# A change to a kernel

A Trainium2 kernel in raw Bass. Each change is traced through the code before it is run; then its result is given, and at the end why.

## The inputs

From the reference program:

~~~python
kernel_name = 'mk_perceiver_d2_seqx_r4_5b85a5'
~~~

The reference program's inputs, by name, type and shape:

~~~text
x: float32 [64, 64, 256]
ctx_1024: float32 [64, 256, 256]
mask_BxS2_ik0: int32 [64, 256]
L0_xattn_Wq: float32 [256, 256]
L0_xattn_bq: float32 [256]
L0_xattn_Wk: float32 [256, 256]
L0_xattn_bk: float32 [256]
L0_xattn_Wv: float32 [256, 256]
L0_xattn_bv: float32 [256]
L0_xattn_Wo: float32 [256, 256]
L0_xattn_bo: float32 [256]
L0_attn_context: float32 [2, 512, 192]
L0_attn_Wq: float32 [256, 1024]
L0_attn_Wk: float32 [192, 1024]
L0_attn_Wv: float32 [192, 1024]
L0_attn_Wout: float32 [1024, 256]
L0_attn_bout: float32 [256]
L0_ffn_ew: float32 [6, 3]
L0_ffn_act_w: float32 [6]
L0_ffn_We: float32 [20, 256, 256]
L0_ffn_be: float32 [20, 256]
L0_ffn_Wq: float32 [6, 256, 256]
L0_ffn_Wk: float32 [6, 256, 256]
L0_ffn_Wv: float32 [6, 256, 256]
L0_ffn_Wo: float32 [6, 256, 256]
L0_ffn_ln_g: float32 [256]
L0_ffn_ln_b: float32 [256]
L1_attn_A: float32 [16]
L1_attn_W_b: float32 [16, 256]
L1_attn_b_b: float32 [16]
L1_attn_W_c: float32 [256, 16]
L1_attn_b_c: float32 [256]
L1_attn_D: float32 [256]
L1_attn_W_t: float32 [1, 256]
L1_attn_b_t: float32 [1]
L1_attn_W_o: float32 [256, 256]
L1_attn_b_o: float32 [256]
L1_ffn_W_fc: float32 [1024, 256]
L1_ffn_b_fc: float32 [1024]
L1_ffn_A_fc: float32 [16, 256]
L1_ffn_B_fc: float32 [1024, 16]
L1_ffn_W_proj: float32 [256, 1024]
L1_ffn_b_proj: float32 [256]
L1_ffn_A_proj: float32 [16, 1024]
L1_ffn_B_proj: float32 [256, 16]
~~~

## The kernel

This version passes the check below. Parts that the changes do not touch are left out, as marked.

~~~python
from contextlib import ExitStack
import concourse.bass as bass
from concourse import mybir
F32 = mybir.dt.float32
I32 = mybir.dt.int32
ALU = mybir.AluOpType
ACT = mybir.ActivationFunctionType
AX = mybir.AxisListType
RMAX = bass.bass_isa.ReduceOp.max
P = 128
B, S, D = 64, 64, 256
TOK = B * S
CTX = 256
DH = D // P
BLK = 512
SUB = BLK // P
NBLK = TOK // BLK
LN_EPS = 1e-5
CELL_EPS = 1e-6
def rows(start, size):
    return bass.ds(start, size)
# ... lines 22 to 25 left out
    def sb(self, name, shape, dt=F32):
        return self.ctx.enter_context(self.nc.sbuf_tensor(f"{self.stage}_{name}", shape, dt))
    def ps(self, name, shape):
        return self.ctx.enter_context(self.nc.psum_tensor(f"{self.stage}_{name}", shape, F32))
    def sem(self, name):
        self.sems.append(self.nc.alloc_semaphore(f"{self.stage}_{name}"))
        return self.sems[-1]
# ... lines 33 to 52 left out
    def __init__(self, mem, const, bank_pair, name="", eps="eps"):
        self.ident, self.mhalf, self.eps = const["ident"], const["mhalf"], const[eps]
# ... lines 55 to 66 left out
        self.turned = mem.sem(name + "turned")
# ... lines 68 to 111 left out
def block_rows(x):
    return x.rearrange("(s p) d -> p s d", p=P)
def stage_masked_attention(nc, mem, const, x_in, ctx_in, mask_in, W_q, b_q, W_k, b_k, W_v, b_v, W_o, b_o, x_out):
    HEADS, DIM = 16, 16
    HALF_HEADS = P // DIM
    PAIRS = HEADS // 2
    KT = CTX // P
    UNITS = TOK // P
    STEPS = PAIRS
    PER_BATCH = STEPS // 2
    ROW, ROWS = 4, 2 * DIM
    GROUPS = 2 * DH
    SCALE = DIM ** -0.5
    SHUT = 1e20 * SCALE
    HI, LO = 0, 1
    PASSES = ((HI, HI), (HI, LO), (LO, HI))
    F32R = mybir.dt.float32r
    ident, mhalf = const["ident"], const["mhalf"]
# ... lines 130 to 152 left out
    xnT = mem.sb("xnT", [P, DH, P])
    w_kv = mem.sb("w_kv", [P, 2, 2, DH, D], F32R)
    ctxT = mem.sb("ctxT", [P, 2, DH, 2 * CTX], F32R)
    qT = mem.sb("qT", [P, 2, DH, 2, S], F32R)
# ... lines 157 to 159 left out
    prob = mem.sb("prob", [P, 2, PAIRS, CTX])
    row_min = mem.sb("row_min", [P, 2, PAIRS])
    ones = mem.sb("ones", [P, ROWS])
    probT = mem.sb("probT", [P, PER_BATCH, 2, KT, P])
    parity = mem.sb("parity", [P, 2])
    o_sb = mem.sb("o", [P, 2, DH, 2, S])
    oT = mem.sb("oT", [P, DH, P])
# ... lines 167 to 170 left out
    w_lo = mem.sem("w_lo")
# ... lines 172 to 186 left out
    q_hi = mem.sem("q_hi")
# ... lines 188 to 196 left out
    exp_done = mem.sem("exp_done")
    turn_ready = mem.sem("turn_ready")
# ... lines 199 to 201 left out
    inv_ready = mem.sem("inv_ready")
# ... lines 203 to 206 left out
    y_ready = mem.sem("y_ready")
    y_stored = [mem.sem(f"y_stored{i}") for i in range(2)]
    block = mem.block()
    W_LOADS = 8
    Q, K, V, O = range(4)
# ... lines 212 to 325 left out
    def _(pe):
# ... lines 327 to 396 left out
        def turn_probs(u, t):
            g = u * STEPS + t
            b, s = t // PER_BATCH, t % PER_BATCH
            pe.wait_ge(exp_done, g + 1)
            if t > 0 or positive(u):
                pe.wait_ge(turn_copied, g)
            for i in range(2):
                for kt in range(KT):
                    mm = pe.transpose(turn[:, (i * KT + kt) * P:(i * KT + kt + 1) * P], prob[:, b, s * 2 + i, kt * P:(kt + 1) * P], ident[:, :])
            mm.then_inc(turn_ready, 1)
        def attend(u, k, j):
# ... lines 408 to 413 left out
            for what in (VALUE, SUM):
                at = (what * DH + hf) * P
# ... lines 416 to 478 left out
    def _(act):
# ... lines 480 to 495 left out
        def copy_q(v_):
# ... lines 497 to 499 left out
            for oh in range(DH):
                ins = act.activation(qT[:, HI, oh].rearrange("p b q -> p (b q)"), ring[1][:, oh * P:(oh + 1) * P], ACT.Identity, bias=bias[:, Q, oh:oh + 1])
# ... lines 502 to 508 left out
        def exp(u, t):
            b, s = t // PER_BATCH, t % PER_BATCH
            act.wait_ge(min_found, u * STEPS + t + 1)
            for i in range(2):
                p = s * 2 + i
                ins = act.activation(prob[:, b, p, :], prob[:, b, p, :], ACT.Exp, bias=row_min[:, b, p:p + 1], scale=-1.0)
            ins.then_inc(exp_done, 1)
# ... lines 516 to 520 left out
        def store(u, k):
            act.wait_ge(y_ready, u + 1)
            act.dma_start(x_out[rows(u * P, P), :], x_res[:, k, :]).then_inc(y_stored[k], 16)
# ... lines 524 to 569 left out
        for k in range(2):
            act.wait_ge(y_stored[k], 16 * (UNITS // 2))
    @block.vector
    def _(dve):
# ... lines 574 to 581 left out
        def find_min(u, k, t):
            g = u * STEPS + t
            b, s = t // PER_BATCH, t % PER_BATCH
            if s == 0:
                if b == 0:
                    dve.wait_ge(shut_ready, u + 1)
                if positive(u):
                    dve.wait_ge(turn_ready, (u - 1) * STEPS + (b + 1) * PER_BATCH)
                dve.wait_ge(score_ready, u * 2 + b + 1)
                dve.memset(score_cell[:, :], 0.0)
            for i in range(2):
                p = s * 2 + i
                ins = dve.tensor_tensor_reduce(prob[:, b, p, :], score[p % ROW][:, p // ROW * CTX:(p // ROW + 1) * CTX],
                                               shut[:, k, b].rearrange("p t r -> p (t r)"), 1.0, 3.4e38, ALU.add, ALU.min,
                                               row_min[:, b, p:p + 1])
            ins.then_inc(min_found, 1)
        def copy_turned(u, t):
            dve.wait_ge(turn_ready, u * STEPS + t + 1)
            if t >= PER_BATCH or positive(u):
                dve.wait_ge(heads_ready, u * GROUPS + t // 2 - 1)
            dve.tensor_copy(probT[:, t % PER_BATCH].rearrange("p i k q -> p (i k q)"), turn[:, :]).then_inc(turn_copied, 1)
        def low(dst, src, hi):
            return dve.tensor_tensor(dst, src, hi.bitcast(F32), ALU.subtract)
        def low_biased(dst, src, b, hi):
            return dve.scalar_tensor_tensor(dst, src, b, hi.bitcast(F32), ALU.add, ALU.subtract)
        def q_lo(v_):
            dve.wait_ge(q_hi, v_ + 1)
            for oh in range(DH):
                lo, hi = (qT[:, part, oh].rearrange("p b q -> p (b q)") for part in (LO, HI))
                ins = low_biased(lo, ring[1][:, oh * P:(oh + 1) * P], bias[:, Q, oh:oh + 1], hi)
            ins.then_inc(q_copied, 1)
        def k_lo(v_, k, oh):
            dve.wait_ge(k_hi, v_ * DH + oh + 1)
            low_biased(kT[:, k, LO, oh, :], ring[oh][:, :], bias[:, K, oh:oh + 1], kT[:, k, HI, oh, :]).then_inc(k_copied, 1)
        def ctx_lo(v_, h):
            dve.wait_ge(ctx_hi, v_ * DH + h + 1)
            low(ctxT[:, LO, h, :], ring[h][:, :], ctxT[:, HI, h, :]).then_inc(in_copied, 1)
        def pick(u, b):
# ... lines 620 to 623 left out
            for what in (VALUE, SUM):
                ins = dve.tensor_scalar(o_sb[:, what, :, b, :], src[:, what, :, 0, :], parity[:, 0:1], None, ALU.mult)
            ins.then_inc(o_picked, 1)
            dve.wait_ge(o_picked, u * 4 + b * 2 + 1)
            for what in (VALUE, SUM):
                ins = dve.scalar_tensor_tensor(o_sb[:, what, :, b, :], src[:, what, :, 1, :], parity[:, 1:2], o_sb[:, what, :, b, :],
                                               ALU.mult, ALU.add)
            ins.then_inc(o_picked, 1)
        def invert(u):
            dve.wait_ge(o_picked, (u + 1) * 4)
            sums = o_sb[:, SUM].rearrange("p h b q -> p (h b q)")
            dve.reciprocal(sums, sums).then_inc(inv_ready, 1)
        def finish(u, k):
            dve.wait_ge(bias_added, u + 1)
            dve.wait_ge(y_mm, u + 2)
            dve.tensor_tensor(x_res[:, k, :], ring[0][:, 0:D], x_res[:, k, :], ALU.add).then_inc(y_ready, 1)
# ... lines 640 to 668 left out
        dve.tensor_reduce(parity[:, :], head_mask[:, :].rearrange("p (r o) -> p o r", o=2), AX.X, ALU.add).then_inc(prep_step, 1)
# ... lines 670 to 672 left out
        low(w_kv[:, :, LO].rearrange(merge), wT[:, K:V + 1].rearrange(merge), w_kv[:, :, HI].rearrange(merge)).then_inc(w_lo, 1)
        for h in range(DH):
            ctx_lo(0, h)
        dve.tensor_copy(oT[:, :, :], bias[:, V, :].unsqueeze(2).to_broadcast([P, DH, P])).then_inc(prep_step, 1)
        q_lo(0)
        dve.wait_ge(y_mm, 1)
        dve.tensor_tensor(out_bias[:, :], heads[:, 0:D], out_bias[:, :], ALU.add).then_inc(prep_step, 1)
# ... lines 680 to 689 left out
def stage_wide_attention(nc, mem, const, x_in, context, W_q, W_k, W_v, W_out, b_out, x_out):
    CD = context.shape[2]
    KEYS = context.shape[0] * context.shape[1]
    HEADS, DIM = W_q.shape[1] // P, P
    KB = KEYS // P
    CP, CT = CD // 2, 2
    SHARP = 1.5 * DIM ** -0.5
    HALF = BLK // 2
    UNITS = HEADS * NBLK
    POOL_BIASES = NBLK - SUB
    FIRST_QUERY, FIRST_SCORES = 2, (4, 5)
    W_LOADS = 4 * 16
    KV = 4
# ... lines 703 to 713 stand in the diff
    out_bias = mem.sb("out_bias", [P, D])
    w_qo = mem.sb("w_qo", [P, 2, 2 * D])
# ... lines 716 to 730 stand in the diff
    mean_var = mem.sb("mean_var", [P, NBLK * SUB, 2])
    var_eps = mem.sb("var_eps", [P, NBLK * SUB])
    neg_mean = mem.sb("neg_mean", [P, NBLK * SUB])
    rstd = mem.sb("rstd", [P, NBLK * SUB])
    shift = mem.sb("shift", [P, NBLK * SUB])
    c_loaded = mem.sem("c_loaded")
# ... lines 737 to 751 left out
    w_lo = mem.sem("w_lo")
    kv_ready = mem.sem("kv_ready")
    kv_hi = mem.sem("kv_hi")
    kv_lo = mem.sem("kv_lo")
    q_ready = mem.sem("q_ready")
    q_hi = mem.sem("q_hi")
    q_lo = mem.sem("q_lo")
    score_ready = mem.sem("score_ready")
    max_found = mem.sem("max_found")
# ... lines 761 to 770 stand in the diff
    y_ready = mem.sem("y_ready")
    y_added = mem.sem("y_added")
    y_stored = mem.sem("y_stored")
    block = mem.block()
    def walk(eng, unit):
        def head(pair, par, last):
            with eng.Fori(0, NBLK // 2 - 1) as i:
                for j in (1, 2):
                    unit(pair, par, i * 2 + j, j % 2, "mid")
# ... lines 780 to 783 left out
        with eng.Fori(0, HEADS // 2 - 1) as pair:
            head(pair, 0, False)
            head(pair, 1, False)
        head(HEADS // 2 - 1, 0, False)
        head(HEADS // 2 - 1, 1, True)
    def head_and_unit(pair, par, n):
        h = pair * 2 + par
        return h, h * NBLK + n
    def kv_dst(par, i, part):
        if i < 2:
            return kT[:, par, part, i * 512:(i + 1) * 512]
# ... lines 795 to 804 stand in the diff
            col = rows((pair * 2 + par) * DIM, DIM)
            for at, w in ((0, W_k), (1, W_v)):
                sp.dma_start(w_kv[:, par, at, :, :], w[:, col].rearrange("(t p) i -> p t i", p=CP)).then_inc(w_loaded[par], 16)
            sp.dma_start(w_qo[:, par, 0:D].rearrange("p (t i) -> p t i", i=DIM),
                         W_q[:, col].rearrange("(t p) i -> p t i", p=P)).then_inc(w_loaded[par], 16)
            sp.dma_start(w_qo[:, par, D:2 * D], W_out[col, :]).then_inc(w_loaded[par], 16)
        sp.dma_start(c_sb, context.rearrange("b m c -> (b m) c").rearrange("(t p) c -> p t c", p=P)).then_inc(c_loaded, 16)
# ... lines 812 to 829 stand in the diff
        def rstd_of(n):
            at = slice(n * SUB, (n + 1) * SUB)
            pool.wait_ge(var_ready, n + 1)
            pool.tensor_scalar(neg_mean[:, at], mean_var[:, at, 0], -1.0, None, ALU.mult).then_inc(var_step, 1)
            pool.tensor_tensor(var_eps[:, at], mean_var[:, at, 1], const["eps"][:, 0:SUB], ALU.add).then_inc(var_step, 1)
            pool.wait_ge(var_step, n * 3 + 2)
            pool.tensor_tensor(rstd[:, at], var_eps[:, at], const["mhalf"][:, 0:SUB], ALU.pow).then_inc(var_step, 1)
            pool.wait_ge(var_step, n * 3 + 3)
            pool.tensor_tensor(shift[:, at], neg_mean[:, at], rstd[:, at], ALU.mult).then_inc(shift_ready, 1)
        def add_bias(n):
# ... lines 840 to 860 stand in the diff
            if i < 2:
                for c in range(CT):
                    mm = pe.matmul(bank, w_kv[:, par, 0, c, :], cT[:, c, i * 512:(i + 1) * 512], start=(c == 0), stop=(c == CT - 1))
            else:
                for k in range(KB // 2):
                    kb = (i - 2) * (KB // 2) + k
                    for c in range(CT):
                        mm = pe.matmul(bank[:, k * DIM:(k + 1) * DIM], cT[:, c, kb * P:(kb + 1) * P], w_kv[:, par, 1, c, :],
                                       start=(c == 0), stop=(c == CT - 1))
            mm.then_inc(kv_ready, 1)
# ... lines 871 to 877 stand in the diff
            for half in range(KEYS // 512):
                for i, (a, b) in enumerate(PASSES):
# ... lines 880 to 903 stand in the diff
        def project_out(half, hf, par):
            pe.wait_ge(o_lo, half + 1)
            for s in range(2):
                for i, (a, b) in enumerate(PASSES):
                    mm = pe.matmul(misc_ps[:, s * D:(s + 1) * D], oT[:, hf, a, s * P:(s + 1) * P], w_qo_split[:, par, b, D:2 * D],
                                   start=(i == 0), stop=(i == 2))
            mm.then_inc(y_ready, 1)
        def unit(pair, par, n, u_par, edge):
            h, u = head_and_unit(pair, par, n)
            g = u * SUB
# ... lines 914 to 924 stand in the diff
                    if s == 2:
                        pe.wait_ge(q_lo, u + 2)
# ... lines 927 to 950 stand in the diff
            for i in range(KEYS // 512):
                for t in range(4):
                    mm = pe.transpose(score[0:CP, c, (i * 4 + t) * P:(i * 4 + t + 1) * P], c_sb[:, i * 4 + t, c * CP:(c + 1) * CP],
                                      ident[:, :])
                mm.then_inc(c_turned, 1)
        pe.wait_ge(c_copied, CT * (KEYS // 512))
        pe.wait_ge(w_loaded[0], W_LOADS)
        for i in range(KV):
            kv(0, i, first_bank(i))
        for n in range(NBLK):
            pe.wait_ge(xn_ready, n + 1)
            for t in range(DH):
                if n:
                    pe.wait_ge(xn_lo, (n - 1) * DH + t + 1)
# ... lines 965 to 983 stand in the diff
            project_out(half, hf, 1)
    @block.scalar
    def _(act):
        def weights_hi(head, par):
# ... lines 988 to 1024 stand in the diff
            act.activation(cT[:, c, at:at + 512], score[0:CP, c, at:at + 512], ACT.Copy).then_inc(c_copied, 1)
        def normalise(n):
            act.wait_ge(shift_ready, n + 1)
            if n >= 2:
                act.wait_ge(xn_turned, (n - 1) * DH)
            for s in range(SUB):
                at = n * SUB + s
                ins = act.activation(xn[:, n % 2, s, :], x_all[:, at, :], ACT.Identity, bias=shift[:, at:at + 1], scale=rstd[:, at:at + 1])
            ins.then_inc(xn_ready, 1)
# ... lines 1034 to 1051 stand in the diff
    @block.vector
    def _(dve):
        def low(dst, src, hi):
            return dve.tensor_tensor(dst, src, hi.bitcast(F32), ALU.subtract)
        def weights_lo(count, par):
            dve.wait_ge(w_hi, count)
# ... lines 1058 to 1105 stand in the diff
                        dve.wait_ge(xn_ready, NBLK)
                    x = x_all[:, (POOL_BIASES + s) * SUB:(POOL_BIASES + s + 1) * SUB, :]
                    dve.tensor_tensor(x, x, out_bias[:, :].unsqueeze(1).to_broadcast([P, SUB, D]), ALU.add).then_inc(bias_added, 1)
            if edge == "first":
                dve.wait_ge(bias_added, NBLK)
        def turned_lo(n):
            for t in range(DH):
                dve.wait_ge(xn_hi, n * DH + t + 1)
                block = slice(n * BLK, (n + 1) * BLK)
                low(xnT[:, LO, t, block], turn_ps[t][:, :], xnT[:, HI, t, block]).then_inc(xn_lo, 1)
        def stats_of(n):
            dve.wait_ge(x_loaded[n], 16)
            for s in range(n * SUB, (n + 1) * SUB):
                ins = dve.bn_stats(stats[:, s, :], x_all[:, s, :])
            ins.then_inc(stats_ready, 1)
            dve.wait_ge(stats_ready, n + 1)
# ... lines 1122 to 1146 stand in the diff
    EDGES = W_e.shape[0]
    ROW = HEADS // DH
    GROUPS = SUB * DH
    SCALE = DIM ** -0.5
    ITER = NBLK // 2
    ident = const["ident"]
    edge, source = [], []
# ... lines 1154 to 1162 left out
    HI, LO = 0, 1
    PASSES = ((HI, HI), (HI, LO), (LO, HI))
    F32R = mybir.dt.float32r
    MAT = DH * D
# ... lines 1167 to 1189 left out
    qT = mem.sb("qT", [P, DH, BLK])
    kT = mem.sb("kT", [P, DH, BLK])
    v = mem.sb("v", [P, 2, SUB, 2, P])
    prob = mem.sb("prob", [P, 2, ROW, BLK])
    row_max = mem.sb("row_max", [P, ROW, GROUPS])
    row_sum = mem.sb("row_sum", [P, ROW, GROUPS])
    inv_sum = mem.sb("inv_sum", [P, ROW, GROUPS])
    probT = mem.sb("probT", [P, ROW, BLK])
    oT = mem.sb("oT", [P, 2, DH, BLK], F32R)
# ... lines 1199 to 1232 left out
    exp_done = mem.sem("exp_done")
    summed = mem.sem("summed")
    inv_ready = mem.sem("inv_ready")
    prob_ready = mem.sem("prob_ready")
    res_ready = mem.sem("res_ready")
    z_step = mem.sem("z_step")
    y_ready = mem.sem("y_ready")
    y_stored = [mem.sem(f"y_stored{i}") for i in range(2)]
# ... lines 1241 to 1248 left out
    def raw_w(c, m):
        buf, at = (raw_places[0], m) if c % 2 == 0 else (raw_places[1 + m // 4], m % 4)
# ... lines 1251 to 1257 left out
    def half(h):
# ... lines 1259 to 1269 left out
    PROJ_ROUND = (2 * NODES - 2) * PROJ_SLOT + 2 * PROJ_LAST
# ... lines 1271 to 1291 left out
    def _(sp):
# ... lines 1293 to 1297 left out
        sp.dma_start(x_ln[:, :, :], block_rows(x_in[0:BLK, :])).then_inc(x_loaded, 16)
# ... lines 1299 to 1333 left out
    def _(pe):
# ... lines 1335 to 1339 left out
        for c in range(NODES):
            raw_here(pe, c)
            for f in range(3):
# ... lines 1343 to 1350 left out
                for oh in range(DH):
                    at = n * DH + oh
# ... lines 1353 to 1402 left out
        def scores(use, proj):
# ... lines 1404 to 1415 left out
        def turn_probs(use, a, r, X):
            pe.wait_ge(prob_ready, a * ROW + r + 1)
            dst = ring_bank(use + T_AT + r, T_AT + r)
            for s in range(SUB):
                mm = pe.transpose(dst[:, s * P:(s + 1) * P], prob[:, X, r, s * P:(s + 1) * P], ident[:, :])
            mm.then_inc(ring_ready, 1)
# ... lines 1422 to 1445 left out
        def add_output(a):
            for ih in range(DH):
                pe.wait_ge(attended_lo, a * DH + ih + 1)
                for oh in range(DH):
                    for j, (a_, b_) in enumerate(PASSES):
                        mm = pe.matmul(acc[oh][:, :], weight(a_, OUT_AT, ih, half(oh)), oT[:, b_, ih, :], start=False,
                                       stop=(ih == DH - 1 and j == 2))
                    if ih == DH - 1:
                        mm.then_inc(acc_ready, 1)
# ... lines 1455 to 1561 left out
        def exp(a, r, X):
            act.wait_ge(subtracted, a * ROW + r + 1)
            act.activation(prob[:, X, r, :], prob[:, X, r, :], ACT.Exp, scale=SCALE).then_inc(exp_done, 1)
# ... lines 1565 to 1578 left out
        def store(i, X):
            act.wait_ge(y_ready, i * 2 + X + 1)
            act.dma_start(block_rows(x_out[rows((i * 2 + X) * BLK, BLK), :]), x_res[:, X]).then_inc(y_stored[X], 16)
# ... lines 1582 to 1641 left out
    def _(dve):
# ... lines 1643 to 1648 left out
        def low(dst, src, hi, bias=None):
            if bias is None:
                return dve.tensor_tensor(dst, src, hi.bitcast(F32), ALU.subtract)
            return dve.scalar_tensor_tensor(dst, src, bias, hi.bitcast(F32), ALU.add, ALU.subtract)
# ... lines 1653 to 1731 left out
        def body(i, last):
            for c, X in slots():
# ... lines 1734 to 1764 left out
                if c in (3, 4) and X == 0 and not last:
                    Y = c - 3
# ... lines 1767 to 1771 left out
def stage_context_attention(nc, mem, const, x_in, ctx_in, x_out):
    PAIR = 2 * S
    UNITS = TOK // PAIR
    NBUF = 8
    KT = CTX // P
    ident, mhalf = const["ident"], const["mhalf"]
# ... lines 1778 to 1785 left out
    xnT = mem.sb("xnT", [P, 2, DH, P])
    ctxT = mem.sb("ctxT", [P, 2, DH, 2 * CTX])
    row_max = mem.sb("row_max", [P, 2])
    neg_max = mem.sb("neg_max", [P, 2])
    prob = mem.sb("prob", [P, 2, CTX])
    row_sum = mem.sb("row_sum", [P, 2])
    inv_sum = mem.sb("inv_sum", [P, 2])
    probT = mem.sb("probT", [P, 2, KT, P])
# ... lines 1794 to 1805 left out
    turned = mem.sem("turned")
# ... lines 1807 to 1810 left out
    max_ready = mem.sem("max_ready")
    exp_done = mem.sem("exp_done")
# ... lines 1813 to 1815 left out
    inv_ready = mem.sem("inv_ready")
    y_ready = mem.sem("y_ready")
    y_stored = [mem.sem(f"y_stored{i}") for i in range(2)]
# ... lines 1819 to 1841 left out
        def store(u, k):
            pool.wait_ge(var_ready, u + 1)
            pool.tensor_tensor(var_eps[:, k % 2, :], mean_var[:, k, 1:2], const["eps"][:, 0:1], ALU.add).then_inc(eps_added, 1)
            pool.wait_ge(eps_added, u + 1)
            pool.tensor_tensor(rstd[:, k, :], var_eps[:, k % 2, :], mhalf[:, 0:1], ALU.pow).then_inc(rstd_ready, 1)
# ... lines 1847 to 1875 left out
        def turn_probs(u, k):
            j = k % 2
            pe.wait_ge(exp_done, u + 1)
            if exists(u, k, -1):
                pe.wait_ge(probT_copied, u)
            for t in range(KT):
                mm = pe.transpose(probT_ps[:, t * P:(t + 1) * P], prob[:, j, t * P:(t + 1) * P], ident[:, :])
            mm.then_inc(probT_ready, 1)
# ... lines 1884 to 1924 left out
        def exp(u, k):
            j = k % 2
            act.wait_ge(max_ready, u + 1)
            if exists(u, k, -2):
                act.wait_ge(probT_ready, u - 1)
                act.wait_ge(inv_ready, u - 1)
            act.activation(prob[:, j, :], score[j][:, 0:CTX], ACT.Exp, bias=neg_max[:, j:j + 1],
                           accum_out=row_sum[:, j:j + 1]).then_inc(exp_done, 1)
# ... lines 1933 to 1940 left out
        def store(u, k):
            act.wait_ge(y_ready, u + 1)
            act.dma_start(x_out[rows(u * PAIR, PAIR), :], y_sb[:, k % 2, :]).then_inc(y_stored[k % 2], 16)
# ... lines 1944 to 1968 left out
        def find_max(u, k):
            j = k % 2
            dve.wait_ge(score_ready, u + 1)
            dve.tensor_reduce(row_max[:, j:j + 1], score[j][:, 0:CTX], AX.X, ALU.max).then_inc(max_found, 1)
            dve.wait_ge(max_found, u + 1)
            if exists(u, k, -2):
                dve.wait_ge(exp_done, u - 1)
            dve.tensor_scalar(neg_max[:, j:j + 1], row_max[:, j:j + 1], -1.0, None, ALU.mult).then_inc(max_ready, 1)
# ... lines 1977 to 2006 left out
    ident = const["ident"]
    bank = [mem.ps(f"bank{i}", [P, 512]) for i in range(8)]
# ... lines 2009 to 2025 left out
    x_all = mem.sb("x_all", [P, NBLK * SUB, D])
    xnT = mem.sb("xnT", [P, 2, DH, BLK])
# ... lines 2028 to 2046 left out
    y_ready = mem.sem("y_ready")
    y_stored = mem.sem("y_stored")
# ... lines 2049 to 2145 left out
        def store(n):
            act.wait_ge(y_ready, (n + 1) * 2)
            act.dma_start(block_rows(x_out[rows(n * BLK, BLK), :]), of_block(n)).then_inc(y_stored, 16)
# ... lines 2149 to 2179 left out
        def stats_of(n):
            if isinstance(n, int) and n < EARLY:
                dve.wait_ge(x_loaded[n], 16)
            else:
                dve.wait_ge(rest_loaded, 16)
            norm.vector_stats(dve, n, of_block(n))
# ... lines 2186 to 2219 left out
def stage_ffn(nc, mem, const, x_in, W_fc, b_fc, A_fc, B_fc, W_proj, b_proj, A_proj, B_proj, x_out):
# ... lines 2221 to 2227 left out
    HI, LO = 0, 1
    PASSES = ((HI, HI), (HI, LO), (LO, HI))
    F32R = mybir.dt.float32r
    ident = const["ident"]
    bank = [mem.ps(f"bank{i}", [P, 512]) for i in range(8)]
# ... lines 2233 to 2245 left out
    scale = mem.sb("scale", [P, 2])
    inv_scale = mem.sb("inv_scale", [P, 2])
    x_all = mem.sb("x_all", [P, NBLK * SUB, D])
    w_split = {"fc": mem.sb("ws_fc", [P, 2, DH, F], F32R), "proj": mem.sb("ws_proj", [P, 2, FT, D], F32R)}
    xnT = mem.sb("xnT", [P, 2, DH, BLK], F32R)
# ... lines 2251 to 2266 left out
    w_lo = mem.sem("w_lo")
# ... lines 2268 to 2272 left out
    y_ready = mem.sem("y_ready")
    y_stored = mem.sem("y_stored")
# ... lines 2275 to 2303 left out
    TURNS = list(turns())
# ... lines 2305 to 2431 left out
        def store(n, j, first, last):
            act.wait_ge(y_ready, (n + 1) * 2)
            act.dma_start(block_rows(x_out[rows(n * BLK, BLK), :]), of_block(n)).then_inc(y_stored, 16)
# ... lines 2435 to 2457 left out
        def find_max(m):
            dve.wait_ge(w_loaded[NAMES[m]], 16)
            dve.tensor_reduce(amax[:, m:m + 1], flat(w[NAMES[m]]), AX.X, ALU.max, apply_absolute_value=True).then_inc(max_found, 1)
# ... lines 2461 to 2483 left out
        def low(dst, src, hi):
            return dve.tensor_tensor(dst, src, hi.bitcast(F32), ALU.subtract)
# ... lines 2486 to 2540 left out
        mem = Memory(nc, outer, "const")
        const = {"ident": mem.sb("ident", [P, P])} | {n: mem.sb(n, [P, 8]) for n in ("mhalf", "eps", "eps_cell")}
# ... lines 2543 to 2560 left out
~~~

## The check

Each version is built for the chip and then run in the instruction-level simulator with its race detector on. The run must end, and the outputs must be finite and agree with the reference within bounds. A version can fail by a data race, a semaphore race, a deadlock, NaN or inf, wrong values, a read of memory that it has not written, or a refusal by the build. The simulator fills memory that was never written with NaN and refuses most reads of bytes that still belong to an earlier tile.

## Change 1, to the kernel above

~~~diff
--- before.py
+++ after.py
@@ -703,11 +703,17 @@
     HI, LO = 0, 1
     PASSES = ((HI, HI), (HI, LO), (LO, HI))
     F32R = mybir.dt.float32r
+    F16 = mybir.dt.float16
+    LIFT = 15 * 0.6931471805599453
+    V_TOP = 2.0 ** 14
     ident = const["ident"]
     score = mem.ps("score", [P, 2, KEYS])
     turn_ps = [mem.ps(f"turn{i}", [P, 512]) for i in range(2)]
-    pv_ps = mem.ps("pv", [P, 2, HALF])
+    pv_ps = mem.ps("pv", [P, HALF])
     misc_ps = mem.ps("misc", [P, 512])
+    pv_banks = (pv_ps, turn_ps[0][:, 0:HALF])
+    query_ps = turn_ps[1]
+    kv_banks = (misc_ps, misc_ps, query_ps, query_ps)
     x_all = mem.sb("x_all", [P, NBLK * SUB, D])
     xnT = mem.sb("xnT", [P, 2, DH, TOK], F32R)
     cT = mem.sb("cT", [CP, CT, KEYS])
@@ -716,15 +722,22 @@
     w_qo_split = mem.sb("w_qo_split", [P, 2, 2, 2 * D], F32R)
     w_kv = mem.sb("w_kv", [CP, 2, 2, CT, DIM])
     kT = mem.sb("kT", [P, 2, 2, KEYS], F32R)
-    v = mem.sb("v", [P, 2, 2, KB, DIM], F32R)
+    v = mem.sb("v", [P, 2, 2, KB, DIM], F16)
     qT = mem.sb("qT", [P, 2, 2, BLK], F32R)
     row_max = mem.sb("row_max", [P, 2])
     neg_max = mem.sb("neg_max", [P, 2])
-    row_sum = mem.sb("row_sum", [P, 2])
-    inv_sum = mem.sb("inv_sum", [P, 2])
+    row_sum = mem.sb("row_sum", [P, 2, SUB])
+    inv_sum = mem.sb("inv_sum", [P, 2, SUB])
     prob = mem.sb("prob", [P, 2, KEYS])
-    probT = mem.sb("probT", [P, 2, 2, KB, HALF], F32R)
+    parts = mem.sb("parts", [P, 2, 2 * KEYS], F16)
+    probT = mem.sb("probT", [P, 2, 2, 2, 2 * KB, P], F16)
+    top = mem.sb("top", [P, 2])
+    all_top = mem.sb("all_top", [P, 2])
+    bound = mem.sb("bound", [P, 1])
+    v_down = mem.sb("v_down", [P, 1])
+    v_up = mem.sb("v_up", [P, 1])
     oT = mem.sb("oT", [P, 2, 2, HALF], F32R)
+    w_v_all = probT[0:CP, 0, 0].rearrange("p s k q -> p (s k q)").bitcast(F32).rearrange("p (t i) -> p t i", t=CT)
     c_sb = x_all[:, NBLK * SUB - KB:NBLK * SUB, 0:CD]
     xn = prob[:, :, :].rearrange("p x (s d) -> p x s d", d=D)
     stats = mem.sb("stats", [P, NBLK * SUB, 6])
@@ -761,10 +774,14 @@
     max_ready = mem.sem("max_ready")
     exp_done = mem.sem("exp_done")
     inv_ready = mem.sem("inv_ready")
-    prob_ready = mem.sem("prob_ready")
-    turn_ready = mem.sem("turn_ready")
-    turn_hi = mem.sem("turn_hi")
-    turn_lo = mem.sem("turn_lo")
+    part_hi = mem.sem("part_hi")
+    part_lo = mem.sem("part_lo")
+    turned = [mem.sem(f"turned{s}") for s in range(SUB)]
+    w_v_loaded = mem.sem("w_v_loaded")
+    top_set = mem.sem("top_set")
+    top_found = mem.sem("top_found")
+    top_shared = mem.sem("top_shared")
+    v_scaled = mem.sem("v_scaled")
     pv_ready = mem.sem("pv_ready")
     o_hi = mem.sem("o_hi")
     o_lo = mem.sem("o_lo")
@@ -795,10 +812,6 @@
         return v[:, par, part, (i - 2) * (KB // 2):(i - 1) * (KB // 2), :].rearrange("p k d -> p (k d)")
     def first_bank(i):
         return score[:, i // 2, i % 2 * 512:(i % 2 + 1) * 512]
-    def turned_dst(s, bank, part):
-        return probT[:, s // 2, part, bank * (KB // 2):(bank + 1) * (KB // 2), s % 2 * P:(s % 2 + 1) * P]
-    def turned_src(bank):
-        return turn_ps[bank][:, :].rearrange("p (k q) -> p k q", q=P)
     @block.sync
     def _(sp):
         def weights(pair, par):
@@ -812,18 +825,39 @@
         for n in range(NBLK):
             if (n + 1) * SUB > NBLK * SUB - KB:
                 sp.wait_ge(c_turned, CT * (KEYS // 512))
+                sp.wait_ge(top_found, 1)
             sp.dma_start(x_all[:, n * SUB:(n + 1) * SUB, :], block_rows(x_in[n * BLK:(n + 1) * BLK, :])).then_inc(x_loaded[n], 16)
             if n == 0:
                 weights(0, 0)
                 sp.dma_start(out_bias[:, :], b_out.partition_broadcast(P)).then_inc(bias_loaded, 16)
+            if n == 1:
+                sp.dma_start(w_v_all, W_v.rearrange("(t p) i -> p t i", p=CP)).then_inc(w_v_loaded, 16)
         weights(0, 1)
-        with sp.Fori(1, HEADS // 2) as pair:
-            for par in range(2):
-                sp.wait_ge(y_ready, (pair * 2 + par - 1) * (2 * NBLK))
-                weights(pair, par)
-        with sp.Fori(0, NBLK) as n:
+        def turn_probs(u, u_par, s):
+            hf = s // 2
+            sp.wait_ge(part_lo, u * SUB + s + 1)
+            if u >= 1:
+                sp.wait_ge(turned[s], u * 16)
+                sp.wait_ge(pv_ready, u * 2 - 1 + hf)
+            sp.dma_start_transpose(out=probT[:, u_par, hf, s % 2], in_=parts[:, s % 2, :]).then_inc(turned[s], 16)
+        def unit(pair, par, n, u_par, edge):
+            h, u = head_and_unit(pair, par, n)
+            for s in range(SUB):
+                turn_probs(u, u_par, s)
+            if edge == "close" and h + 2 < HEADS:
+                sp.wait_ge(w_lo, h + 1)
+                sp.wait_ge(kv_lo, (h + 1) * KV)
+                weights(pair + 1, par)
+            if h == HEADS - 1 and n >= 2:
+                store(n - 2)
+        def store(n):
             sp.wait_ge(y_added, n * 2 + ((HEADS - 1) * NBLK + 1) * 2)
-            sp.dma_start(block_rows(x_out[rows(n * BLK, BLK), :]), x_all[:, rows(n * SUB, SUB), :]).then_inc(y_stored, 16)
+            sp.dma_start(block_rows(x_out[n * BLK:(n + 1) * BLK, :]), x_all[:, n * SUB:(n + 1) * SUB, :]).then_inc(y_stored, 16)
+        for h in range(HEADS):
+            for n in range(NBLK):
+                unit(h // 2, h % 2, n, n % 2, "close" if n == NBLK - 1 and h + 1 < HEADS else "mid")
+        for n in (NBLK - 2, NBLK - 1):
+            store(n)
         sp.wait_ge(y_stored, 16 * NBLK)
     @block.gpsimd
     def _(pool):
@@ -840,21 +874,26 @@
             pool.wait_ge(xn_ready, n + 1)
             x = x_all[:, n * SUB:(n + 1) * SUB, :]
             pool.tensor_tensor(x, x, out_bias[:, :].unsqueeze(1).to_broadcast([P, SUB, D]), ALU.add).then_inc(bias_added, 1)
-        for n in range(NBLK - 1):
+        for n in range(2):
+            rstd_of(n)
+        for m in range(2):
+            pool.wait_ge(top_found, m + 1)
+            pool.partition_all_reduce(all_top[:, m:m + 1], top[:, m:m + 1], P, RMAX).then_inc(top_shared, 1)
+        for n in range(2, NBLK - 1):
             rstd_of(n)
         pool.wait_ge(bias_loaded, 16)
         add_bias(0)
         rstd_of(NBLK - 1)
         for n in range(1, POOL_BIASES):
             add_bias(n)
-        def scale_probs(g, s):
-            pool.wait_ge(inv_ready, g + 1)
-            pool.tensor_tensor(prob[:, s, :], prob[:, s, :], inv_sum[:, s:s + 1].to_broadcast([P, KEYS]), ALU.mult).then_inc(prob_ready, 1)
-        scale_probs(0, 0)
+        def take_rest(g, s):
+            pool.wait_ge(part_hi, g + 1)
+            pool.tensor_tensor(parts[:, s, KEYS:2 * KEYS], prob[:, s, :], parts[:, s, 0:KEYS], ALU.subtract).then_inc(part_lo, 1)
+        take_rest(0, 0)
         with pool.Fori(0, UNITS * SUB // 2 - 1) as i:
             for s in range(2):
-                scale_probs(i * 2 + s + 1, 1 - s)
-        scale_probs(UNITS * SUB - 1, 1)
+                take_rest(i * 2 + s + 1, 1 - s)
+        take_rest(UNITS * SUB - 1, 1)
     @block.tensor
     def _(pe):
         def kv(par, i, bank):
@@ -871,7 +910,7 @@
         def query(par, n):
             for i, (a, b) in enumerate(PASSES):
                 for t in range(DH):
-                    mm = pe.matmul(misc_ps[:, :], w_qo_split[:, par, a, t * DIM:(t + 1) * DIM], xnT[:, b, t, rows(n * BLK, BLK)],
+                    mm = pe.matmul(query_ps[:, :], w_qo_split[:, par, a, t * DIM:(t + 1) * DIM], xnT[:, b, t, rows(n * BLK, BLK)],
                                    start=(i == 0 and t == 0), stop=(i == 2 and t == DH - 1))
             mm.then_inc(q_ready, 1)
         def scores(g, par, u_par, s):
@@ -880,24 +919,16 @@
                     mm = pe.matmul(score[:, s % 2, half * 512:(half + 1) * 512], qT[:, u_par, a, s * P:(s + 1) * P],
                                    kT[:, par, b, half * 512:(half + 1) * 512], start=(i == 0), stop=(i == 2))
             mm.then_inc(score_ready, 1)
-        def turn_probs(g, s, banks_used):
-            pe.wait_ge(prob_ready, g + 1)
-            for bank in range(2):
-                if banks_used:
-                    pe.wait_ge(turn_lo, g * 2 - 1 + bank)
-                for k in range(KB // 2):
-                    at = bank * (KB // 2) + k
-                    mm = pe.transpose(turn_ps[bank][:, k * P:(k + 1) * P], prob[:, s % 2, at * P:(at + 1) * P], ident[:, :])
-                mm.then_inc(turn_ready, 1)
-        def attend(half, hf, par, part, bank_used):
+        def attend(u, u_par, hf, par, part):
             if part == 0:
-                pe.wait_ge(turn_lo, half * 4 + 4)
-                if bank_used:
-                    pe.wait_ge(o_lo, half)
+                for s in range(2):
+                    pe.wait_ge(turned[hf * 2 + s], u * 16 + 16)
+                if not isinstance(u, int) or u >= 1:
+                    pe.wait_ge(o_lo, u * 2 - 1 + hf)
             for k in range(KB // 2):
                 kb = part * (KB // 2) + k
                 for i, (a, b) in enumerate(PASSES):
-                    mm = pe.matmul(pv_ps[:, hf, :], v[:, par, a, kb, :], probT[:, hf, b, kb, :],
+                    mm = pe.matmul(pv_banks[hf][:, :], v[:, par, a, kb, :], probT[:, u_par, hf, :, b * KB + kb, :],
                                    start=(kb == 0 and i == 0), stop=(kb == KB - 1 and i == 2))
             if part == 1:
                 mm.then_inc(pv_ready, 1)
@@ -914,11 +945,8 @@
             before = 1 - par if edge == "open" else par
             behind = 1 - par if edge == "close" else par
             for s in range(SUB):
-                if edge == "close" and s >= 1:
-                    pe.wait_ge(kv_lo, (h + 1) * KV + s)
-                if edge == "open" and s == 0:
-                    pe.wait_ge(kv_lo, (h + 1) * KV)
-                turn_probs(g + s, s, edge != "first" or s >= 1)
+                if s < 2 or edge != "last":
+                    pe.wait_ge(exp_done, g + s + 1)
                 if s < 2:
                     scores(g + s + 2, par, u_par, s + 2)
                 elif edge != "last":
@@ -927,24 +955,25 @@
                         if edge == "close":
                             pe.wait_ge(kv_lo, (h + 1) * KV + 2)
                     scores(g + s + 2, behind, 1 - u_par, s - 2)
+                if s == 3:
+                    attend(u, u_par, 0, par, 0)
+                elif edge != "first":
+                    hf, part = (s + 1) // 2, (s + 1) % 2
+                    attend(u - 1, 1 - u_par, hf, before, part)
                 if edge == "close":
                     if s == 0:
                         pe.wait_ge(w_loaded[behind], (pair + par + 1) * W_LOADS)
-                    pe.wait_ge(turn_lo, (g + s) * 2 + 1)
-                    kv(behind, s, turn_ps[0][:, :])
-                if s >= 2:
-                    attend(u * 2, 0, par, s - 2, edge != "first")
-                elif edge != "first":
-                    attend(u * 2 - 1, 1, before, s, True)
+                        pe.wait_ge(y_added, u * 2 - 2)
+                    pe.wait_ge(kv_lo, (h + 1) * KV + s)
+                    kv(behind, s, kv_banks[s][:, :])
                 if edge != "first" and s >= 2:
-                    if s == 2 and edge != "last":
-                        pe.wait_ge(q_lo, u + 2)
-                    else:
-                        pe.wait_ge(y_added, u * 2 - 4 + s)
+                    pe.wait_ge(y_added, u * 2 - 4 + s)
                     project_out(u * 2 - 4 + s, s - 2, before)
                 if s == 0 and edge != "last":
                     if edge == "close":
                         pe.wait_ge(w_lo, h + 2)
+                    if edge == "open":
+                        pe.wait_ge(kv_lo, (h + 1) * KV)
                     query(behind, 0 if edge == "close" else n + 1)
         pe.wait_ge(c_loaded, 16)
         for c in range(CT):
@@ -965,19 +994,16 @@
                 for s in range(SUB):
                     mm = pe.transpose(turn_ps[t][:, s * P:(s + 1) * P], xn[:, n % 2, s, t * P:(t + 1) * P], ident[:, :])
                 mm.then_inc(xn_turned, 1)
-            if n == FIRST_QUERY:
-                pe.wait_ge(w_lo, 1)
-                query(0, 0)
-            if n in FIRST_SCORES:
-                if n == FIRST_SCORES[0]:
-                    pe.wait_ge(kv_lo, KV)
-                    pe.wait_ge(q_lo, 1)
-                s = FIRST_SCORES.index(n)
-                scores(s, 0, 0, s)
         pe.wait_ge(xn_lo, NBLK * DH)
+        pe.wait_ge(w_lo, 1)
+        query(0, 0)
+        pe.wait_ge(kv_lo, KV)
+        pe.wait_ge(q_lo, 1)
+        for s in range(2):
+            scores(s, 0, 0, s)
         walk(pe, unit)
-        for part in range(2):
-            attend(UNITS * 2 - 1, 1, 1, part, True)
+        for hf, part in ((0, 1), (1, 0), (1, 1)):
+            attend(UNITS - 1, 1, hf, 1, part)
         for hf in range(2):
             half = UNITS * 2 - 2 + hf
             pe.wait_ge(y_added, half)
@@ -988,37 +1014,50 @@
             act.activation(w_qo_split[:, par, HI, :], w_qo[:, par, :], ACT.Copy).then_inc(w_hi, 1)
         def kv_hi_part(par, i, bank, count):
             act.wait_ge(kv_ready, count)
-            act.activation(kv_dst(par, i, HI), bank, ACT.Copy).then_inc(kv_hi, 1)
+            if i < 2:
+                act.activation(kv_dst(par, i, HI), bank, ACT.Copy).then_inc(kv_hi, 1)
+            else:
+                act.activation(kv_dst(par, i, HI), bank, ACT.Copy, scale=v_down[:, :]).then_inc(kv_hi, 1)
         def query_hi(u, u_par):
             act.wait_ge(q_ready, u + 1)
-            act.activation(qT[:, u_par, HI, :], misc_ps[:, :], ACT.Copy).then_inc(q_hi, 1)
+            act.activation(qT[:, u_par, HI, :], query_ps[:, :], ACT.Copy).then_inc(q_hi, 1)
         def output_hi(half, hf):
-            act.wait_ge(pv_ready, half + 1)
-            act.activation(oT[:, hf, HI, :], pv_ps[:, hf, :], ACT.Copy).then_inc(o_hi, 1)
-        def exp(g, s):
+            act.wait_ge(pv_ready, half + 3)
+            act.activation(oT[:, hf, HI, :], pv_banks[hf][:, :], ACT.Copy, scale=v_up[:, :]).then_inc(o_hi, 1)
+        def exp(u, u_par, s):
+            g = u * SUB + s
             act.wait_ge(max_ready, g + 1)
+            if not isinstance(g, int) or g >= 2:
+                act.wait_ge(part_lo, g - 1)
             act.activation(prob[:, s % 2, :], score[:, s % 2, :], ACT.Exp, bias=neg_max[:, s % 2:s % 2 + 1], scale=SHARP,
-                           accum_out=row_sum[:, s % 2:s % 2 + 1]).then_inc(exp_done, 1)
+                           accum_out=row_sum[:, u_par, s:s + 1]).then_inc(exp_done, 1)
+        def take_leading(u, s):
+            g = u * SUB + s
+            act.wait_ge(exp_done, g + 1)
+            if s >= 2:
+                act.wait_ge(turned[s - 2], u * 16 + 16)
+            elif not isinstance(u, int) or u >= 1:
+                act.wait_ge(turned[s + 2], u * 16)
+            act.activation(parts[:, s % 2, 0:KEYS], prob[:, s % 2, :], ACT.Copy).then_inc(part_hi, 1)
         def unit(pair, par, n, u_par, edge):
             h, u = head_and_unit(pair, par, n)
             g = u * SUB
             for s in range(SUB):
-                if s + 1 < SUB or edge != "last":
-                    exp(g + s + 1, (s + 1) % 2)
+                if s + 1 < SUB:
+                    exp(u, u_par, s + 1)
+                    take_leading(u, s + 1)
+                elif edge != "last":
+                    exp(u + 1, 1 - u_par, 0)
+                    take_leading(u + 1, 0)
                 if s == 0 and edge == "close":
                     act.wait_ge(w_loaded[1 - par], (pair + par + 1) * W_LOADS)
                     weights_hi(h + 1, 1 - par)
-                if edge != "first" and s % 2 == 0:
+                if edge != "first" and s % 2 == 1:
                     output_hi(u * 2 - 2 + s // 2, s // 2)
-                for bank in range(2):
-                    act.wait_ge(turn_ready, (g + s) * 2 + bank + 1)
-                    if bank == 0 and s % 2 == 0 and edge != "first":
-                        act.wait_ge(pv_ready, u * 2 - 1 + s // 2)
-                    act.activation(turned_dst(s, bank, HI), turned_src(bank), ACT.Copy).then_inc(turn_hi, 1)
                 if s == 1 and edge != "last":
                     query_hi(u + 1, 1 - u_par)
                 if edge == "close":
-                    kv_hi_part(1 - par, s, turn_ps[0][:, :], (h + 1) * KV + s + 1)
+                    kv_hi_part(1 - par, s, kv_banks[s][:, :], (h + 1) * KV + s + 1)
         for i in range(CT * (KEYS // 512)):
             act.wait_ge(c_turned, i + 1)
             c, at = i // 2, i % 2 * 512
@@ -1034,18 +1073,22 @@
         act.wait_ge(w_loaded[0], W_LOADS)
         weights_hi(0, 0)
         normalise(0)
-        for i in range(KV):
+        for i in range(2):
             kv_hi_part(0, i, first_bank(i), i + 1)
         normalise(1)
         for n in range(NBLK):
+            if n == 2:
+                act.wait_ge(v_scaled, 3)
+                for i in range(2, KV):
+                    kv_hi_part(0, i, first_bank(i), i + 1)
             for t in range(DH):
                 act.wait_ge(xn_turned, n * DH + t + 1)
                 act.activation(xnT[:, HI, t, n * BLK:(n + 1) * BLK], turn_ps[t][:, :], ACT.Copy).then_inc(xn_hi, 1)
             if n + 2 < NBLK:
                 normalise(n + 2)
-            if n == FIRST_QUERY:
-                query_hi(0, 0)
-        exp(0, 0)
+        query_hi(0, 0)
+        exp(0, 0, 0)
+        take_leading(0, 0)
         walk(act, unit)
         for hf in range(2):
             output_hi(UNITS * 2 - 2 + hf, hf)
@@ -1058,48 +1101,56 @@
             low(w_qo_split[:, par, LO, :], w_qo[:, par, :], w_qo_split[:, par, HI, :]).then_inc(w_lo, 1)
         def kv_lo_part(par, i, bank, count):
             dve.wait_ge(kv_hi, count)
-            low(kv_dst(par, i, LO), bank, kv_dst(par, i, HI)).then_inc(kv_lo, 1)
+            if i < 2:
+                low(kv_dst(par, i, LO), bank, kv_dst(par, i, HI)).then_inc(kv_lo, 1)
+            else:
+                dve.scalar_tensor_tensor(kv_dst(par, i, LO), bank, v_down[:, :], kv_dst(par, i, HI), ALU.mult, ALU.subtract).then_inc(kv_lo, 1)
         def query_lo(u, u_par):
             dve.wait_ge(q_hi, u + 1)
-            low(qT[:, u_par, LO, :], misc_ps[:, :], qT[:, u_par, HI, :]).then_inc(q_lo, 1)
+            low(qT[:, u_par, LO, :], query_ps[:, :], qT[:, u_par, HI, :]).then_inc(q_lo, 1)
         def output_lo(half, hf):
             dve.wait_ge(o_hi, half + 1)
-            low(oT[:, hf, LO, :], pv_ps[:, hf, :], oT[:, hf, HI, :]).then_inc(o_lo, 1)
-        def add_output(half, hf, n):
-            x = x_all[:, rows(n * SUB + hf * 2, 2), :].rearrange("p s d -> p (s d)")
+            dve.scalar_tensor_tensor(oT[:, hf, LO, :], pv_banks[hf][:, :], v_up[:, :], oT[:, hf, HI, :].bitcast(F32), ALU.mult, ALU.subtract)\
+                .then_inc(o_lo, 1)
+        def add_output(half, hf, n, u_par):
             dve.wait_ge(y_ready, half + 1)
-            dve.tensor_tensor(x, misc_ps[:, :], x, ALU.add).then_inc(y_added, 1)
+            for s in range(hf * 2, hf * 2 + 2):
+                x = x_all[:, rows(n * SUB + s, 1), :].rearrange("p s d -> p (s d)")
+                ins = dve.scalar_tensor_tensor(x, misc_ps[:, s % 2 * D:(s % 2 + 1) * D], inv_sum[:, u_par, s:s + 1], x, ALU.mult, ALU.add)
+            ins.then_inc(y_added, 1)
         def find_max(g, s):
             one = slice(s % 2, s % 2 + 1)
             dve.wait_ge(score_ready, g + 1)
             dve.tensor_reduce(row_max[:, one], score[:, s % 2, :], AX.X, ALU.max).then_inc(max_found, 1)
             dve.wait_ge(max_found, g + 1)
-            dve.tensor_scalar(neg_max[:, one], row_max[:, one], -SHARP, None, ALU.mult).then_inc(max_ready, 1)
-        def invert_sum(g, s):
-            dve.wait_ge(exp_done, g + 1)
-            dve.reciprocal(inv_sum[:, s:s + 1], row_sum[:, s:s + 1]).then_inc(inv_ready, 1)
+            dve.tensor_scalar(neg_max[:, one], row_max[:, one], -SHARP, LIFT, ALU.mult, ALU.add).then_inc(max_ready, 1)
+        def invert_sum(u, u_par, s):
+            dve.wait_ge(exp_done, u * SUB + s + 1)
+            dve.reciprocal(inv_sum[:, u_par, s:s + 1], row_sum[:, u_par, s:s + 1]).then_inc(inv_ready, 1)
         def unit(pair, par, n, u_par, edge):
             h, u = head_and_unit(pair, par, n)
             g = u * SUB
             block_before = NBLK - 1 if edge == "open" else n - 1
             for s in range(SUB):
-                if s + 1 < SUB or edge != "last":
-                    invert_sum(g + s + 1, (s + 1) % 2)
+                if s < 2 or edge != "last":
+                    find_max(g + s + 2, s)
+                if edge != "first" and s == 3:
+                    add_output(u * 2 - 2, 0, block_before, 1 - u_par)
+                if s + 1 < SUB:
+                    invert_sum(u, u_par, s + 1)
                 if s == 0 and edge == "close":
                     weights_lo(h + 2, 1 - par)
-                if edge != "first" and s % 2 == 0:
+                if edge != "first" and s % 2 == 1:
                     output_lo(u * 2 - 2 + s // 2, s // 2)
-                for bank in range(2):
-                    dve.wait_ge(turn_hi, (g + s) * 2 + bank + 1)
-                    low(turned_dst(s, bank, LO), turned_src(bank), turned_dst(s, bank, HI)).then_inc(turn_lo, 1)
-                    if bank == 0 and (s < 2 or edge != "last"):
-                        find_max(g + s + 2, s)
                 if s == 1 and edge != "last":
                     query_lo(u + 1, 1 - u_par)
                 if edge == "close":
-                    kv_lo_part(1 - par, s, turn_ps[0][:, :], (h + 1) * KV + s + 1)
-                if edge != "first" and s >= 2:
-                    add_output(u * 2 - 4 + s, s - 2, block_before)
+                    kv_lo_part(1 - par, s, kv_banks[s][:, :], (h + 1) * KV + s + 1)
+                if edge != "first" and s == 3:
+                    add_output(u * 2 - 1, 1, block_before, 1 - u_par)
+                    dve.wait_ge(y_added, u * 2)
+                if s == 3 and edge != "last":
+                    invert_sum(u + 1, 1 - u_par, 0)
                 if edge == "first":
                     if s == 0:
                         dve.wait_ge(bias_loaded, 16)
@@ -1122,25 +1173,45 @@
             for s in range(n * SUB, (n + 1) * SUB):
                 ins = dve.bn_aggr(mean_var[:, s, :], stats[:, s, :])
             ins.then_inc(var_ready, 1)
+        def find_top(m, of):
+            dve.tensor_reduce(top[0:of.shape[0], m:m + 1], of, AX.XY, ALU.max, apply_absolute_value=True).then_inc(top_found, 1)
+        def scale_values():
+            dve.wait_ge(top_shared, 2)
+            dve.tensor_tensor(bound[:, :], all_top[:, 0:1], all_top[:, 1:2], ALU.mult).then_inc(v_scaled, 1)
+            dve.wait_ge(v_scaled, 1)
+            dve.tensor_scalar(v_up[:, :], bound[:, :], CD / V_TOP, 1e-30, ALU.mult, ALU.max).then_inc(v_scaled, 1)
+            dve.wait_ge(v_scaled, 2)
+            dve.reciprocal(v_down[:, :], v_up[:, :]).then_inc(v_scaled, 1)
+        dve.memset(top[:, :], 0.0).then_inc(top_set, 1)
+        dve.memset(bound[:, :], 0.0).then_inc(pv_ready, 2)
+        dve.wait_ge(c_loaded, 16)
+        dve.wait_ge(top_set, 1)
+        find_top(0, c_sb)
         stats_of(0)
         weights_lo(1, 0)
-        for i in range(KV):
+        for i in range(2):
             kv_lo_part(0, i, first_bank(i), i + 1)
-            if i >= 1:
-                stats_of(i)
+        stats_of(1)
+        dve.wait_ge(w_v_loaded, 16)
+        find_top(1, w_v_all)
+        stats_of(2)
+        scale_values()
+        stats_of(3)
         for n in range(NBLK):
+            if n == 2:
+                for i in range(2, KV):
+                    kv_lo_part(0, i, first_bank(i), i + 1)
             turned_lo(n)
             if n + KV < NBLK:
                 stats_of(n + KV)
-            if n == FIRST_QUERY:
-                query_lo(0, 0)
-            if n in FIRST_SCORES:
-                find_max(FIRST_SCORES.index(n), FIRST_SCORES.index(n))
-        invert_sum(0, 0)
+        query_lo(0, 0)
+        for s in range(2):
+            find_max(s, s)
+        invert_sum(0, 0, 0)
         walk(dve, unit)
         for hf in range(2):
             output_lo(UNITS * 2 - 2 + hf, hf)
-            add_output(UNITS * 2 - 2 + hf, hf, NBLK - 1)
+            add_output(UNITS * 2 - 2 + hf, hf, NBLK - 1, 1)
 def stage_cell(nc, mem, const, x_in, ew, act_w, W_e, b_e, W_q, W_k, W_v, W_o, ln_g, ln_b, x_out):
     NODES, PREV, HEADS = W_q.shape[0], 5, 8
     DIM = D // HEADS
~~~

### Trace

1. The hunks in order.
- Setup: `F16`, `LIFT` and `V_TOP` appear. `pv` shrinks to [P,256]; `pv_banks` is `pv_ps` and half of `turn_ps[0]`; `query_ps` is `turn_ps[1]`; `kv_banks` is misc, misc, query, query.
- SBUF: `v`, `parts` and `probT` are F16. `row_sum` and `inv_sum` become [P,2,SUB]. `top`, `all_top`, `bound`, `v_down`, `v_up` and the overlay `w_v_all` on `probT` are added.
- Semaphores: `part_hi`, `part_lo`, `turned[4]`, `w_v_loaded`, `top_*` and `v_scaled` replace `prob_ready` and `turn_*`.
- SP: unrolled DMA transposes, later weight loads, interleaved stores.
- Pool: two `partition_all_reduce`, and `take_rest` instead of `scale_probs`.
- PE: no probability transposes, a shifted `attend`, new kv banks, first query after the xn loop.
- ACT and DVE: HI/LO halves in F16, V scaled by `v_down`, output scaled by `v_up`, 1/sum applied in `add_output`, new prologue.

2. Space. The four PSUM banks of `score` with KEYS=1024 fit `kv_dst`'s two 512-column K parts. SBUF: `v` goes 16 KiB to 8, `probT` stays at 2·2·2·16·128·2 = 32 KiB, `parts` adds 8 KiB. The net of the declared sizes is under 100 bytes. Whether `psum_tensor` pads the 1 KiB `pv` to a bank, so that `misc` does not straddle, stands in no printed line.

3. Layout. `parts[:, s%2, :]` is [128, 2048] and the output is [128, 16, 128]. Block k holds columns k·128.., HI in 0..7 and LO in 8..15. `probT[:, u_par, hf, :, b*KB+kb, :]` picks exactly that, with 2·128 = 256 moving columns for a 256-column bank. The Trainium skill requires a 2-byte dtype, an SBUF destination, SP or ACT as issuer, and partitions in multiples of 16; these hold. It also asks for 32-byte alignment, which depends on the allocator. All printed transposes of this stage come from SP, so the two-stream corruption does not arise.

4. Range. `LIFT` makes the largest probability 2^15, below F16's limit. `row_sum` carries the same factor, so 1/sum cancels it. |v| is at most CD·top0·top1, and `v_up` is that over 2^14, so scaled V is at most 2^14. HI plus LO gives about 22 bits. `v_up` restores the scale before `project_out`, and `inv_sum[:, u_par, s]` is per query, matching the partitions of `misc_ps`.

5. Is `top[:, 1]` defined above CP? `dve.memset(top...)` and `wait_ge(top_set, 1)` close it. `c_sb` is overwritten by x rows of n=6,7, and `sp.wait_ge(top_found, 1)` protects the new read. `w_v_all` is read in `find_top(1)` before any `max_ready`, and the first transpose depends on `max_ready` through exp, `part_hi` and `part_lo`.

6. Prologue cycle? DVE does stats 0, kv_lo 0 and 1, stats 1, top 1, stats 2, then waits `top_shared` 2. Pool does rstd 0 and 1 (var_ready 2 is met), both reductions, then rstd 2. ACT's `normalise(1)` needs rstd 1 only; `v_scaled` 3 is asked for at n=2, after `scale_values`. PE issued all four kv parts into separate score banks and waits `kv_lo` 4 before `scores`. No cycle.

7. `pv_ready` gets 2 from DVE's memset. SP at u=1 waits 1 and 2; at u=2 it waits 3 and 4, meaning halves 0 and 1 done, the last readers of `probT[:, 0]`. ACT waits half+3, the matching completion. Can PE increment before DVE? PE's first `pv_ready` needs `turned`, which needs exp and `max_ready`, later DVE work in FIFO order. So the increments are ordered. The skill's Key Constraints say compute semaphores increment by 1; whether 2 is refused is not shown, and the skill states +2 nowhere. This stays a residual risk.

8. `parts` reuse. `take_leading(u,2)` waits `turned[0] >= u*16+16`; `take_leading(u+1,0)` waits `turned[2] >= (u+1)*16`. Pool's LO write follows `part_hi`. `exp(g)` waits `part_lo >= g-1`, so Pool has read `prob` of g-2, and ACT's own read came before `part_hi`. Each `turned[s]` has one transfer in flight because of `sp.wait_ge(turned[s], u * 16)`. That closes the shared-count warning of the DMA page.

9. Middle unit u, g=4u. PE s=0: exp_done g+1, scores g+2, attend(u-1,0,part 1), query. s=1: scores g+3, attend(u-1,1,0) with o_lo 2u-2. s=2: q_lo u+2, scores g+4, attend(u-1,1,1), y_added 2u-2, project 2u-2. s=3: scores g+5, attend(u,0,0) with o_lo 2u-1, y_added 2u-1, project 2u-1. ACT takes output_hi(2u-2) at s=1 and output_hi(2u-1) at s=3 after exp(u+1,0), which needs only find_max(g+4) from DVE s=2. DVE at s=3 does find_max(g+5), add 2u-2, output_lo 2u-1, add 2u-1. Every wait is fed by an earlier item on its producer.

10. Close unit. kv 0 into misc waits `y_added` 2u-2; kv 1 waits kv_lo +1; scores at s=2 wait kv_lo +2, so project 2u-2 finds misc free. kv 2 into `query_ps` follows `q_lo` u+2, kv 3 waits kv_lo +3, and the open unit's query waits `kv_lo (h+1)*KV`. DVE runs kv_lo 3 before `add_output(2u-1)`, so no cycle appears. ACT/DVE reads of one bank are chained by `kv_hi`, `q_hi`, `o_hi`, so no collision.

11. Does anything wait on `inv_ready`? Nothing printed. The reciprocal is read as a pointer scalar in `add_output` of the following unit. That waits `y_ready`, which needs `o_lo`, a later DVE completion; in the last unit `output_lo` also comes after the reciprocal of s=3. Overwrites: `invert_sum(u+1, ..., 0)` follows `dve.wait_ge(y_added, u * 2)`. `row_sum` reuse two units later lies behind `max_ready`.

12. Weights. At close of head h, SP waits `w_lo h+1` and `kv_lo (h+1)*KV`, so the raw buffers of that parity are free; `w_qo_split` holds what PE still reads. For h=1, head 2 needs w_loaded[0] = 2·W_LOADS: `pair+par+1` = 2. Stores: n=0 waits ((HEADS-1)·8+1)·2, the end of block 0 in the last head. It sits after unit 2's transposes, so it cannot block PE.

13. Tail. PE attends (0,1), (1,0), (1,1) with o_lo 2·UNITS-2 supplied by the last unit. ACT's final waits are 2·UNITS+1 and +2, and the total is 2+2·UNITS. Balanced.

14. No ordering fault was found. The riskiest access is the DMA write of `probT` two units later, closed by `sp.wait_ge(pv_ready, u * 2 - 1 + hf)` with the initial 2. Open points are the +2 increment, bank padding of `pv` and transpose alignment. The forecast is a pass.

Verdict before the run: it passes the check (chance of passing: 75 in 100).

### Result

The version passed the check.

## Why change 1 passed

A near version failed with a data race:

~~~text
RaceCondition: Single-core race (core 0)
WRITE(wide_x_all) without proper synchronization with prior op READ(wide_x_all) which is DVE instruction #1767, but this WRITE is only synchronized with DVE instructions through #1764. The current op is SDMA packets on HWDGE queue of SP (qSPDynamicHW) engines 0,1,2,3,4,5,6,7,8,9,10,11,12,13,14,15 (#149 on engine 0).
Prior Instruction I-7750 : DVE TensorReduce wait:S[wide_top_set]>=1 out=[dt.float32@wide_top_set:[[2, 128], [1, 1]]] in=[dt.float32@wide_x_all_set+6144:[[8192, 128], [256, 8], [1, 192]]] op=AluOpType.max axis=AxisListType.XY apply_absolute_value=True  update:S[wide_top_found]++1
[cut]
~~~

From that version to this one (the hunks that bear on the fault; 11 others are left out):

~~~diff
--- before.py
+++ after.py
@@ -824,4 +826,5 @@
             if (n + 1) * SUB > NBLK * SUB - KB:
                 sp.wait_ge(c_turned, CT * (KEYS // 512))
+                sp.wait_ge(top_found, 1)
             sp.dma_start(x_all[:, n * SUB:(n + 1) * SUB, :], block_rows(x_in[n * BLK:(n + 1) * BLK, :])).then_inc(x_loaded[n], 16)
             if n == 0:
~~~

The change adds a second reader of `c_sb`. `find_top(0, c_sb)` on DVE reads the context rows inside `x_all`, which the loads for n=6 and n=7 later overwrite. The older guard, `sp.wait_ge(c_turned, CT * (KEYS // 512))`, covers only PE's transposes of `c_sb`. `c_turned` is incremented by PE and says nothing about DVE.

The added `sp.wait_ge(top_found, 1)` closes this. The first increment of `top_found` comes from `find_top(0, c_sb)` itself, and the wait stands before both overwriting loads.

The near version lacked that line. Its message names the pair: a DVE `TensorReduce` over `wide_x_all` with AXIS XY and absolute value, incrementing `wide_top_found`, against a write by the SP queue. The offset 6144 is 24·256, so the read is slots 24 to 31, 192 columns each, which is `c_sb`. SP was ordered with DVE only through #1764, while the read is #1767.

The rule comes from the message and the code: a DMA's write needs a wait, an explicit drain or a barrier that covers every earlier compute reader, on each engine. The kernel before the change printed no DVE read of `c_sb`, so there `c_turned` was the only visible guard needed.

The trace in hindsight. The forecast was right. Step 5 decides the case: it names the overwrite by "x rows of n=6,7" and closes it with `sp.wait_ge(top_found, 1)`, though step 14 ranks the `probT` reuse as riskier. The recounts hold: 76 bytes of growth in the declared SBUF sizes, `pv_ready` waits 3 and 4 at u=2, and final waits 2·UNITS+1 and 2·UNITS+2 against a total of 2+2·UNITS.

The pass settles, for the build and the simulator, the three doubts of step 14: the increment of 2, the placement of the 1 KiB `pv`, and the alignment of the transposes. Steps 2 and 3 left the last two to the allocator, which is not printed. Behaviour on a chip was not run.

To carry over, when a change adds a reader on another engine to a buffer that a DMA later reuses: check that a wait of the DMA's queue, or a barrier, covers this reader, the semaphore waited on being incremented by the reader itself, by a later compute instruction or a drain of its engine, or by an engine that had first waited for it; a wait on the old reader's semaphore does not cover it unless the old reader's engine had waited for the new one.
